# A change to a kernel

A Trainium2 kernel in raw Bass for eight cores. Each change is traced through the code before it is run; then its result is given, and at the end why.

## The inputs

From the reference program:

~~~python
kernel_name = 'mk_sandwich_d1_jaxref_1024_f8de48'
def setup_inputs(seed: int = 0):
    np.random.seed(seed)
    _w = jnp.asarray
    def _L0_attn_setup():
        import math
        import jax, jax.numpy as jnp
        import numpy as np
        NUM_HEAD = 16
        BLOCK_SIZE = 2048
        def get_slopes(n):
            def pow2(n):
                start = 2 ** (-2 ** (-(math.log2(n) - 3)))
                return [start * start ** i for i in range(n)]
            if math.log2(n).is_integer():
                return pow2(n)
            c = 2 ** math.floor(math.log2(n))
            return pow2(c) + get_slopes(2 * c)[0::2][:n - c]
        key = jax.random.key(seed)
        ks = jax.random.split(key, 5)
        B, T, C = (4, 2048, 1024)
        x = jax.random.normal(ks[0], (B, T, C), dtype=jnp.float32)
        Wq = 0.02 * jax.random.normal(ks[1], (C, C), dtype=jnp.float32)
        Wk = 0.02 * jax.random.normal(ks[2], (C, C), dtype=jnp.float32)
        Wv = 0.02 * jax.random.normal(ks[3], (C, C), dtype=jnp.float32)
        Wo = 0.02 * jax.random.normal(ks[4], (C, C), dtype=jnp.float32)
        return {'x': x, 'Wq': Wq, 'Wk': Wk, 'Wv': Wv, 'Wo': Wo}
    _L0_attn_in = _L0_attn_setup()
    def _L0_ffn_setup():
        import jax, jax.numpy as jnp
        import numpy as np
        E = 8
        TOP_K = 2
        LN_EPS = 1e-05
        def _layernorm(x, g, b):
            mu = jnp.mean(x, axis=-1, keepdims=True)
            var = jnp.var(x, axis=-1, keepdims=True)
            return (x - mu) * jax.lax.rsqrt(var + LN_EPS) * g + b
        key = jax.random.key(seed)
        ks = jax.random.split(key, 4)
        B, T, H, HF = (4, 2048, 1024, 2048)
        s_in = 1.0 / np.sqrt(H)
        s_hid = 1.0 / np.sqrt(HF)
        return {'x': jax.random.normal(ks[0], (B, T, H), dtype=jnp.float32), 'ln_g': jnp.ones((H,), dtype=jnp.float32), 'ln_b': jnp.zeros((H,), dtype=jnp.float32), 'rW': jax.random.normal(ks[1], (H, E), dtype=jnp.float32) * s_in, 'rb': jnp.zeros((E,), dtype=jnp.float32), 'W1': jax.random.normal(ks[2], (E, H, HF), dtype=jnp.float32) * s_in, 'b1': jnp.zeros((E, HF), dtype=jnp.float32), 'W2': jax.random.normal(ks[3], (E, HF, H), dtype=jnp.float32) * s_hid, 'b2': jnp.zeros((E, H), dtype=jnp.float32)}
    _L0_ffn_in = _L0_ffn_setup()
    _d = {
        "L0_attn_x": _L0_attn_in["x"],
        "L0_attn_Wq": _L0_attn_in["Wq"],
        "L0_attn_Wk": _L0_attn_in["Wk"],
        "L0_attn_Wv": _L0_attn_in["Wv"],
        "L0_attn_Wo": _L0_attn_in["Wo"],
        "L0_ffn_ln_g": _L0_ffn_in["ln_g"],
        "L0_ffn_ln_b": _L0_ffn_in["ln_b"],
        "L0_ffn_rW": _L0_ffn_in["rW"],
        "L0_ffn_rb": _L0_ffn_in["rb"],
        "L0_ffn_W1": _L0_ffn_in["W1"],
        "L0_ffn_b1": _L0_ffn_in["b1"],
        "L0_ffn_W2": _L0_ffn_in["W2"],
        "L0_ffn_b2": _L0_ffn_in["b2"],
    }
    _x0 = _d["L0_attn_x"]
    _d["L0_attn_x"] = jax.random.normal(jax.random.fold_in(jax.random.key(seed), 1), (8, 2048, 1024), dtype=_x0.dtype)
    del _x0
    return _d
~~~

## The kernel

This version passes the check below. Parts that the changes do not touch are left out, as marked.

~~~python
import math
import contextlib
import numpy as np
import concourse.bass as bass
import concourse.mybir as mybir
from concourse.bass_utils import run_bass_kernel_spmd
F32 = mybir.dt.float32
BF16 = mybir.dt.bfloat16
U8 = mybir.dt.uint8
I32 = mybir.dt.int32
U32 = mybir.dt.uint32
AF = mybir.ActivationFunctionType
# ... lines 13 to 15 left out
NH = 16
HD = 64
E = 8
HF = 2048
EPS = 1e-5
# ... lines 21 to 27 stand in the diff
    m = {}
    col = 0
    for h in range(NH):
        qw = QW[h]
        for qb in range(T // qw):
            qe = qb * qw + qw - 1
            for kb in range(qe // 128 + 1):
                m[(h, qb, kb)] = col
                col += 1
# ... lines 37 to 58 stand in the diff
AR_OB = 155648
# ... lines 60 to 66 stand in the diff
        return [start * start ** i for i in range(m)]
    if math.log2(n).is_integer():
        return pow2(n)
    c = 2 ** math.floor(math.log2(n))
    return pow2(c) + _slopes(2 * c)[0::2][:n - c]
def build_core_program(T=2048):
    assert T == BLK
    TC = T // 128
    QC = T // 512
    NB = 23
    NCH = 4
    NTAB = E * NCH * 128
    FAR = 1 << 20
    ZROW = 520
    SLOTS = E * BLK
    nc = bass.Bass("TRN2", target_bir_lowering=False)
    x_in = nc.dram_tensor("x", [T, C], F32, kind="ExternalInput").ap()
    Wq = nc.dram_tensor("Wq", [C, C], F32, kind="ExternalInput").ap()
    Wk = nc.dram_tensor("Wk", [C, C], F32, kind="ExternalInput").ap()
    Wv = nc.dram_tensor("Wv", [C, C], F32, kind="ExternalInput").ap()
    Wo = nc.dram_tensor("Wo", [C, C], F32, kind="ExternalInput").ap()
    W1 = nc.dram_tensor("W1", [E, C, HF], F32, kind="ExternalInput").ap()
    W2 = nc.dram_tensor("W2", [E, HF, C], F32, kind="ExternalInput").ap()
    b2v = nc.dram_tensor("b2", [E, C], F32, kind="ExternalInput").ap()
    rWv = nc.dram_tensor("rW", [C, E], F32, kind="ExternalInput").ap()
    lgb = nc.dram_tensor("lgb", [128, 2 * CCH], F32, kind="ExternalInput").ap()
    b1r = nc.dram_tensor("b1r", [128, FCH * E], F32, kind="ExternalInput").ap()
    rbc = nc.dram_tensor("rbc", [128, E], F32, kind="ExternalInput").ap()
    amap, acols = _acol_map(T)
    alibi_in = nc.dram_tensor("alibi", [128, acols], F32, kind="ExternalInput").ap()
    nmask_in = nc.dram_tensor("nmask", [128, 128], BF16, kind="ExternalInput").ap()
    ident_in = nc.dram_tensor("ident", [128, 128], BF16, kind="ExternalInput").ap()
    tri_in = nc.dram_tensor("tri", [128, 256], BF16, kind="ExternalInput").ap()
    rtab_in = nc.dram_tensor("rtab", [128, RT_COLS], F32, kind="ExternalInput").ap()
# ... lines 101 to 107 stand in the diff
    w1rows = W1.rearrange("e c f -> (e c) f")
    w2d = nc.dram_tensor("w2d", [NTAB, 4096], BF16, kind="Internal").ap()
    steps = [(c, pi, kb) for c in range(QC) for pi in range(NH // 2) for kb in range(4 * c + 4)]
    S = len(steps)
    pair_end = {}
    for i, (c, pi, kb) in enumerate(steps):
        if kb == 4 * c + 3:
# ... lines 115 to 125 stand in the diff
        if n < 72:
# ... lines 127 to 141 stand in the diff
            n_kv += 1
            ev_no.append(n_kv)
    es = contextlib.ExitStack()
    with es:
        arena = es.enter_context(nc.sbuf_tensor("arena", [128, AR_TOTAL], U8))
        ar_base = nc.lookup_mloc(arena).addr
        def vt(name, shape, dtype, byte_off):
            return nc.alloc_sbuf_tensor_at(name, shape, dtype, offset=ar_base + byte_off)
        qT = [vt("qT%d" % i, [128, CCH * 512], BF16, AR_Q + i * 8192) for i in range(2)]
        kv_off = [AR_KV, AR_KV + KV_STEP, AR_KV + 2 * KV_STEP, AR_WP]
        kT = [vt("kT%d" % i, [128, CCH * 512], BF16, kv_off[i]) for i in range(QC)]
        vg = [vt("vg%d" % i, [128, 32 * RW], BF16, kv_off[i] + 8192) for i in range(QC)]
        lbr_s = vt("lbr_s", [128, CCH * 128], F32, kv_off[2])
        wp = [vt("wp%d" % i, [128, 4096], BF16, AR_WP + i * 8192) for i in range(6)]
        zTc = [vt("zTc%d" % i, [128, CCH * 512], BF16, off)
               for i, off in enumerate((AR_AT, AR_AT + 8192, AR_H, AR_X1))]
        xpp = vt("xpp", [128, 4096], F32, AR_XPP)
        z1pp = vt("z1pp", [128, 3072], BF16, AR_Z1)
# ... lines 160 to 167 stand in the diff
        zTl = vt("zTl", [128, 4 * C], BF16, AR_ZTL)
        zrow = vt("zrow", [128, 2 * ZROW], I32, AR_ZROW)
        zrowl = vt("zrowl", [128, 4 * ZROW], I32, AR_ZRL)
        hid = [vt("hid%d" % i, [128, FCH * 256], BF16, AR_HID + i * 8192) for i in range(2)]
# ... lines 172 to 177 stand in the diff
        accT = [vt("accT%d" % i, [128, 4 * C], F32, AR_RING + i * 16384) for i in range(4)]
        x1T = [vt("x1T%d" % i, [128, 4 * C], F32, AR_RING + 65536 + i * 16384) for i in range(4)]
        lgb_s = es.enter_context(nc.sbuf_tensor("lgb_s", [128, 2 * CCH], F32))
        rbc_s = es.enter_context(nc.sbuf_tensor("rbc_s", [128, E], F32))
        ident_s = es.enter_context(nc.sbuf_tensor("ident_s", [128, 128], BF16))
        tri_s = es.enter_context(nc.sbuf_tensor("tri_s", [128, 256], BF16))
        rtab_s = es.enter_context(nc.sbuf_tensor("rtab_s", [128, RT_COLS], F32))
        idtab_s = es.enter_context(nc.sbuf_tensor("idtab_s", [128, 17], I32))
        rW_s = es.enter_context(nc.sbuf_tensor("rW_s", [128, CCH * E], F32))
        rWg_s = es.enter_context(nc.sbuf_tensor("rWg_s", [128, CCH * E], BF16))
        b2_s = es.enter_context(nc.sbuf_tensor("b2_s", [8, C], BF16))
# ... lines 189 to 199 stand in the diff
        lgS = es.enter_context(nc.sbuf_tensor("lgS", [128, 4 * 64], F32))
        mskS = es.enter_context(nc.sbuf_tensor("mskS", [128, TC * 16], BF16))
# ... lines 202 to 214 stand in the diff
        PBT = [ps[:, i * 512:(i + 1) * 512].bitcast(BF16) for i in range(8)]
# ... lines 216 to 222 stand in the diff
        s_z3out, s_z3in = sem("s_z3_store"), sem("s_z3_load")
        s_x1st = [sem("s_x1_store0"), sem("s_x1_store1")]
        s_accst = [sem("s_acc_store0"), sem("s_acc_store1")]
        s_pc = [sem("s_precast%d" % i) for i in range(4)]
        s_zi, s_zs = sem("s_zero_rows"), [sem("s_zscatter%d" % i) for i in range(6)]
        s_zg = [sem("s_zg0"), sem("s_zg1")]
        s_b1 = sem("s_b1_of_block")
        s_first = [sem("s_first%d" % i) for i in range(8)]
        s_ring = [sem("s_ring%d" % i) for i in range(16)]
        s_sca = [sem("s_scatter0"), sem("s_scatter1")]
        s_accl = [sem("s_acc_load%d" % i) for i in range(8)]
        s_x1l = [sem("s_x1_load%d" % i) for i in range(4)]
        s_y = sem("s_y_store")
        s_init, s_st0, s_rs0, s_z0 = sem("s_init"), sem("s_st0"), sem("s_rs0"), sem("s_z0")
# ... lines 237 to 245 stand in the diff
        s_mask, s_wd, s_rank, s_slot = sem("s_mask8"), sem("s_wdense"), sem("s_rank"), sem("s_slot")
        s_wT, s_wTc, s_b2, s_d8, s_cnt = sem("s_wT"), sem("s_wTc"), sem("s_b2mix"), sem("s_acc0"), sem("s_count")
        s_rb, s_rbr, s_rwg, s_zin = sem("s_rbias"), sem("s_rbias_done"), sem("s_rwg"), sem("s_zero_init")
        s_tab, s_tz, s_zTev, s_meta = sem("s_tables"), sem("s_tz"), sem("s_zTev"), sem("s_meta")
        s_h, s_gelu, s_w2r, s_o, s_ev = sem("s_h"), sem("s_gelu"), sem("s_w2_read"), sem("s_o"), sem("s_evict")
        s_fst, s_frs, s_ftmp, s_fout = sem("s_fst"), sem("s_frs"), sem("s_ftmp"), sem("s_fout")
        block = es.enter_context(nc.Block())
        def pair_rows(dram, tc, lo, hi):
            return dram[tc * 128:(tc + 2) * 128, lo:hi].rearrange("(two p) c -> p two c", p=128)
        def two(tile, lo):
            return tile[:, lo:lo + 2048].rearrange("p (two q) -> p two q", two=2)
# ... lines 257 to 266 left out
        def st(t, lo, hi):
            return st3[:, t * 40 + lo:t * 40 + hi]
        def zrow_slot(t):
            if t < T_HID:
# ... lines 271 to 286 stand in the diff
            for p in range(2, TC // 2):
                e.wait_ge(s_z0, 2 * p - 2)
                if p >= 4:
# ... lines 290 to 292 left out
            e.wait_ge(s_zin, 1)
            e.dma_start(out=zsd[SLOTS:SLOTS + 128, :], in_=zrow_slot(1)).then_inc(s_zi, 16)
# ... lines 295 to 297 left out
            def x0_in(t):
                i, k = tile_sem(t)
                if t < 2:
                    e.wait_ge(s_z3out, 16)
# ... lines 302 to 327 stand in the diff
                    e.wait_ge(s_x1st[t % 2], 16 * (t // 2))
                e.dma_start(out=x1d[t * 128:(t + 1) * 128, :], in_=x1_slot(t)).then_inc(s_x1st[t % 2], 16)
            def acc_out(t):
                e.wait_ge(s_d8, t + 1)
                if t >= 2:
                    e.wait_ge(s_accst[t % 2], 16 * (t // 2))
                e.dma_start(out=accd[t * 128:(t + 1) * 128, :], in_=x1_slot(t)).then_inc(s_accst[t % 2], 16)
# ... lines 335 to 346 stand in the diff
                if i == 200:
                    e.wait_ge(s_mm, 96)
                    for t in range(T_HID, TC):
                        x0_in(t)
                for t in range(T_HID):
                    if i == it_at[t] + 9:
                        x1_out(t)
                    if i == it_at[t] + 24:
                        acc_out(t)
                    if 2 <= t and i == it_at[t - 2] + 28:
                        x0_in(t)
            for i in range(4, 8):
                e.wait_ge(s_pv, 2 * S)
# ... lines 360 to 382 left out
        def precast(e, n):
# ... lines 384 to 386 left out
            dst = chunk_view(w2d, n).rearrange("p (fc h) -> p fc h", fc=4)
            src = W2[e_, j * 512:(j + 1) * 512, :].rearrange("(fc p) h -> p fc h", p=128)
            e.dma_start(out=dst, in_=src).then_inc(s_pc[n % 4], 16)
# ... lines 390 to 423 left out
        def pool_program(e):
# ... lines 425 to 430 left out
            e.dma_start(out=rW_s[:, :].rearrange("p (cc e) -> p cc e", cc=CCH),
                        in_=rWv.rearrange("(cc p) e -> p cc e", p=128)).then_inc(s_small, 16)
            e.dma_start(out=b2_s[:, :], in_=b2v[:, :]).then_inc(s_small, 16)
# ... lines 434 to 438 left out
            def zscatter(t):
# ... lines 440 to 442 left out
                for k in range(2):
                    e.indirect_dma_start(
                        out=zsd[:, :],
                        out_offset=bass.IndirectOffsetOnAxis(ap=slotI[:, 2 * t + k:2 * t + k + 1], axis=0),
                        in_=zrow_slot(t), in_offset=None).then_inc(s_zs[i], 16)
# ... lines 448 to 452 left out
            for i in range(N_SLOT):
# ... lines 454 to 457 left out
                if i == S + 2:
                    e.wait_ge(s_pv, 2 * S)
# ... lines 460 to 471 left out
            for i in range(4):
                e.wait_ge(s_pc[i], 16 * E)
            e.wait_ge(s_tab, 1)
            gather_z(e, 0)
            e.wait_ge(s_pv, 2 * S)
# ... lines 477 to 480 left out
            for i in range(2):
                e.wait_ge(s_x1st[i], 16 * (TC // 2))
                e.wait_ge(s_accst[i], 16 * (TC // 2))
            for i in range(4, 8):
                gather_w2(e, 1, i, last_row2)
            for b in range(NB):
                if b >= 1:
                    scatter_o(e, b - 1, 1)
                if b + 2 < NB:
                    gather_z(e, b + 2)
                    e.wait_ge(s_h, FCH * (b + 1))
# ... lines 492 to 494 left out
                if b + 2 < NB:
                    for i in range(4, 8):
                        if i < 7:
                            e.wait_ge(s_w2r, 3 * b + i - 3)
                        else:
                            e.wait_ge(s_o, 2 * b + 2)
# ... lines 501 to 507 stand in the diff
                if tc >= 2:
                    e.wait_ge(s_ev0, tc - 1)
                for cc in range(CCH):
                    ins = e.transpose(PT[tc % 2][:, cc * 128:(cc + 1) * 128],
                                      z1[:, cc * 128:(cc + 1) * 128], ident_s[:, :])
# ... lines 513 to 515 left out
            e.wait_ge(s_small, 32)
            e.wait_ge(s_rwg, 1)
            for cc in range(CCH):
                ins = e.matmul(PB[4][:, 0:E], lbr_s[:, cc * 128:(cc + 1) * 128],
                               rW_s[:, cc * E:(cc + 1) * E], start=(cc == 0), stop=(cc == CCH - 1))
            ins.then_inc(s_rb, 1)
            def proj_mm(n, cc, bank):
                kind, c, r = group(n)
                zt = zTc[min(c, 2)]
                if kind < 2:
                    lw = wp[2 * kind + r // 4][:, cc * 512 + (r % 4) * 128:cc * 512 + (r % 4) * 128 + 128]
# ... lines 527 to 530 left out
                return e.matmul(PB[bank], lw, mv, start=(cc == 0), stop=(cc == CCH - 1))
            for n in range(48):
                kind, c, r = group(n)
                if kind == 0 and r == 0:
# ... lines 535 to 537 left out
                if c == 0 and r % 4 == 0:
                    e.wait_ge(s_w[2 * kind + r // 4], 16)
                if n >= 6:
                    wait_evict(e, n - 6)
                for cc in range(CCH):
# ... lines 543 to 546 left out
                if n >= 16 and n % 4 == 2:
                    transpose0(8 + (n - 16) // 4)
# ... lines 549 to 562 stand in the diff
                for cc in range(4 * (k % 2), 4 * (k % 2) + 4):
                    ins = proj_mm(n, cc, half_bank(n))
                if k % 2 == 1:
                    ins.then_inc(s_mm, 1)
            def scores(i):
                c, pi, kb = steps[i]
                lo = max(0, kb - 4 * c) * 128
                for h in range(2):
# ... lines 571 to 574 left out
                    kc = pi * 512 + kb % 4 * 128
                    ins = e.matmul(PB[2 * (i % 2) + h][:, lo:512],
                                   kT[kb // 4][r0:r0 + 64, kc:kc + 128],
                                   qT[c % 2][r0:r0 + 64, pi * 512 + lo:pi * 512 + 512],
                                   start=True, stop=(kb < 4 * c), tile_position=tile)
                    if kb < 4 * c:
                        ins.then_inc(s_sc, 1)
                if kb >= 4 * c:
                    for h in range(2):
                        e.matmul(PB[2 * (i % 2) + h][:, lo:lo + 128], ident_s[:, :], nmask_s[:, :],
                                 start=False, stop=True).then_inc(s_sc, 1)
            def weighted(i):
                c, pi, kb = steps[i]
                g = c * 8 + pi
                lo = max(0, kb - 4 * c) * 128
                for h in range(2):
                    e.wait_ge(s_ex, 2 * i + h + 1)
# ... lines 592 to 600 stand in the diff
                    if t == 0:
# ... lines 602 to 618 stand in the diff
                    lw = TrAttn[(t // 4) % 2][:, cc * 512 + (t % 4) * 128:cc * 512 + (t % 4) * 128 + 128]
                    for cs in range(2):
                        ins = e.matmul(PB[b + cs], lw, wo[cs][:, cc * 512:cc * 512 + 512],
                                       start=(cc == 0), stop=(cc == CCH - 1))
                if q == 3:
                    ins.then_inc(s_wo, 1)
            def turn(t):
                e.wait_ge(s_x1, t + 1)
                e.wait_ge(s_zp, t + 1)
                for cc in range(CCH):
                    ins = e.transpose(PBT[bank_of(t)][:, cc * 128:(cc + 1) * 128],
                                      zrow_slot(t)[:, cc * 64:(cc + 1) * 64].bitcast(BF16), ident_s[:, :])
                ins.then_inc(s_tr3, 1)
            def logits(t):
                e.wait_ge(s_zTr, t + 1)
                for cc in range(CCH):
                    ins = e.matmul(PB[bank_of(t)][:, 0:E], zTr_slot(t)[:, cc * 128:(cc + 1) * 128],
                                   rWg_s[:, cc * E:(cc + 1) * E],
                                   start=(cc == 0), stop=(cc == CCH - 1))
                ins.then_inc(s_lg, 1)
            def rank(t):
                b = bank_of(t)
                e.wait_ge(s_wd, t + 1)
                e.matmul(PB[b][:, 0:8], tri_s[:, 0:128], mskS[:, t * 16:t * 16 + 8],
                         start=True, stop=False)
                e.matmul(PB[b][:, 0:8], tri_s[:, 128:256], macS[:, t * 8:t * 8 + 8],
                         start=False, stop=True)
                e.transpose(PBT[b][0:8, 512:640], mskS[:, t * 16 + 8:t * 16 + 16],
                            ident_s[:, :]).then_inc(s_rank, 1)
# ... lines 648 to 655 stand in the diff
                    ins = e.matmul(PB[bank_of(t) + hs], wT_s[0:8, :], b2_s[0:8, hs * 512:(hs + 1) * 512],
                                   start=True, stop=True)
                ins.then_inc(s_b2, 1)
# ... lines 659 to 665 stand in the diff
                        out_proj(t, i - it_at[t])
                    if i == it_at[t] + 14:
                        turn(t)
                    if i == it_at[t] + 16:
                        logits(t)
                    if i == it_at[t] + 20:
                        rank(t)
                    if i == it_at[t] + 22:
# ... lines 674 to 704 left out
            for b in range(NB):
# ... lines 706 to 725 left out
                e.wait_ge(s_gelu, FCH * (b + 1))
                for h in range(2):
                    if b > 0:
                        e.wait_ge(s_ev, 2 * (b - 1) + h + 1)
                    for fc in range(FCH):
# ... lines 731 to 736 left out
                        for hs in range(2):
                            o = (fc % 4) * 1024 + hs * 512
                            ins = e.matmul(PB[2 * h + hs], hid[b % 2][:, fc * 256 + h * 128:fc * 256 + h * 128 + 128],
                                           ring[slot][:, o:o + 512],
                                           start=(fc == 0), stop=(fc == FCH - 1))
# ... lines 742 to 744 left out
        def rsqrt_rows(e, st):
            e.activation(st[:, 14:15], st[:, 13:14], AF.Ln, bias=epsv[:, 0:1], scale=1.0)
            e.drain()
# ... lines 748 to 761 stand in the diff
                evict_q(n, n % 6)
                if n in (1, 3):
# ... lines 764 to 769 stand in the diff
                for h in range(2):
                    e.wait_ge(s_sc, 2 * i + h + 1)
                    if i >= 4:
                        e.wait_ge(s_pv, 2 * (i - 4) + h + 1)
                    qw = QW[2 * pi + h]
                    for a in range(lo // qw * qw, 512, qw):
                        a0 = max(lo, a)
                        ac = amap[(2 * pi + h, (c * 512 + a) // qw, kb)]
                        ins = e.activation(slab[i % 4][:, h * 512 + a0:h * 512 + a + qw],
                                           PB[2 * (i % 2) + h][:, a0:a + qw], AF.Exp,
                                           bias=alibi_s[:, ac:ac + 1], scale=0.125)
# ... lines 781 to 800 left out
            def turned(t):
                e.wait_ge(s_tr3, t + 1)
                e.copy(zTr_slot(t), PBT[bank_of(t)][:, :]).then_inc(s_zTr, 1)
            for i in range(N_SLOT):
                if i < S:
                    exps(i)
                for t in range(T_HID):
                    if i == it_at[t] + 6:
                        rstd1(t)
                    if i == it_at[t] + 10:
                        rstd2(t)
                    if i == it_at[t] + 12:
                        rstd3(t)
                    if i == it_at[t] + 18:
# ... lines 815 to 822 stand in the diff
                if T_HID <= k - 1 < TC:
                    rstd2(k - 1)
# ... lines 825 to 830 left out
            for b in range(NB):
# ... lines 832 to 834 left out
                for fc in range(FCH):
                    e.wait_ge(s_h, FCH * b + fc + 1)
                    e.activation(hid[b % 2][:, fc * 256:(fc + 1) * 256], PB[4 + fc % 2][:, 0:256], AF.Gelu,
# ... lines 838 to 857 left out
        def tables(e):
# ... lines 859 to 903 left out
            e.tensor_scalar(zidx[:, :], tb[:, 520:520 + 2 * NB], rtab_s[:, 113:114], None, ALU.add)
            e.tensor_scalar(v3, ebS[:, :], 7.0, None, ALU.min)
            e.drain()
            e.tensor_tensor(ehot[:, :].rearrange("p (b e) -> p b e", e=8), bc(tb, 616, 616 + NB, 8),
# ... lines 908 to 912 left out
            v4 = tb[:, 664:664 + NB]
            e.tensor_scalar(same, same, float(FAR), None, ALU.mult)
            e.drain()
            e.scalar_tensor_tensor(v4, v3, float(C), same, ALU.mult, ALU.add)
            e.scalar_tensor_tensor(v3, v3, float(NCH * 128), same, ALU.mult, ALU.add)
            e.drain()
            e.tensor_tensor(widx1[:, :].rearrange("p (b j) -> p b j", j=CCH), bc(tb, 664, 664 + NB, CCH),
                            bc_mid(rtab_s, 120, 120 + CCH, NB), ALU.add)
            e.tensor_tensor(widx[:, :].rearrange("p (b j) -> p b j", j=NCH), bc(tb, 616, 616 + NB, NCH),
                            bc_mid(rtab_s, 114, 114 + NCH, NB), ALU.add)
            return e.drain()
# ... lines 924 to 937 stand in the diff
                e.wait_ge(s_x[(tc // 2) % 2], 16 * (tc // 4 + 1))
                row_stats(e, xb, sp).then_inc(s_st0, 1)
# ... lines 940 to 944 left out
            def evac0(tc):
                e.wait_ge(s_tr0, tc + 1)
                dst = zTc[tc // 4][:, :].rearrange(
                    "p (cc t) -> p cc t", cc=CCH)[:, :, (tc % 4) * 128:(tc % 4) * 128 + 128]
                e.tensor_copy(dst, PT[tc % 2][:, 0:1024].rearrange(
                    "p (cc q) -> p cc q", cc=CCH)).then_inc(s_ev0, 1)
# ... lines 951 to 953 left out
            norm0(2)
            evac0(1)
# ... lines 956 to 961 stand in the diff
            e.tensor_copy(lbr_s[:, :].rearrange("p (cc q) -> p cc q", q=128), bc(lgb_s, CCH, 2 * CCH, 128))
            e.drain().then_inc(s_rwg, 1)
            e.wait_ge(s_rb, 1)
            e.tensor_add(rbc_s[:, :], rbc_s[:, :], PB[4][:, 0:E])
            e.drain().then_inc(s_rbr, 1)
            def evict_kv(n, bank):
                kind, c, r = group(n)
                e.wait_ge(s_mm, n + 1)
                if kind == 1:
# ... lines 971 to 981 stand in the diff
            norm0(6)
            evac0(4)
# ... lines 984 to 987 left out
            for n in range(16, 48):
                evict_kv(n, n % 6)
                if n % 4 == 0:
                    norm0(8 + (n - 16) // 4)
                if n % 4 == 3:
# ... lines 993 to 1019 stand in the diff
                e.bn_stats(st(t, 0, 6), PB[b])
                e.bn_stats(st(t, 6, 12), PB[b + 1])
# ... lines 1022 to 1115 left out
            for i in range(N_SLOT):
                if i in evict_at:
                    evict(evict_at[i])
                if i in recip_at:
                    recip(recip_at[i])
                if i in norm_at:
                    normalise(norm_at[i])
                for t in range(T_HID):
                    if i == it_at[t] + 4:
                        d1(t)
                    if i == it_at[t] + 8:
                        d2(t)
                    if i == it_at[t] + 11:
                        d4(t)
                    if i == it_at[t] + 13:
                        d6(t)
                    if i == it_at[t] + 15:
                        d3(t)
                    if i == it_at[t] + 17:
                        d5(t)
                    if i == it_at[t] + 19:
                        d7(t)
                    if i == it_at[t] + 21:
                        slots(t)
                    if i == it_at[t] + 23:
# ... lines 1141 to 1151 stand in the diff
                if T_HID <= k - 1 < TC:
                    d2(k - 1)
# ... lines 1154 to 1160 left out
                    d7(k - 3)
                if T_HID <= k - 4 < TC:
                    slots(k - 4)
# ... lines 1164 to 1169 stand in the diff
                e.wait_ge(s_tz, b + 1)
                if b >= 2:
                    e.wait_ge(s_h, FCH * (b - 1))
                for cc in range(CCH):
                    e.tensor_scalar(zT[b % 2][:, cc * 256:(cc + 1) * 256],
                                    PT[cc // 4][:, (cc % 4) * 256:(cc % 4) * 256 + 256],
                                    lgb_s[:, cc:cc + 1], lgb_s[:, CCH + cc:CCH + cc + 1],
                                    ALU.mult, ALU.add)
                e.drain().then_inc(s_zTev, 1)
                e.tensor_tensor(b1x[:, :].rearrange("p (f e) -> p f e", e=E),
                                b1_s[:, :].rearrange("p (f e) -> p f e", e=E),
                                bc_mid(ehot, b * E, (b + 1) * E, FCH), ALU.mult)
# ... lines 1182 to 1184 left out
                e.tensor_reduce(b1g[b % 2][:, :], b1x[:, :].rearrange("p (f e) -> p f e", e=E),
                                AX, ALU.add).then_inc(s_b1, 1)
                zf = zg[b % 2][:, :].rearrange("p (h r) -> p h r", h=2)[:, :, 512:517].bitcast(F32)
                w1_, w2_ = wv[:, 4 * b:4 * b + 2], wv[:, 4 * b + 2:4 * b + 4]
                e.scalar_tensor_tensor(w1_, zf[:, :, 1:2].squeeze(2), ebS[:, b:b + 1], zf[:, :, 3:4].squeeze(2),
# ... lines 1190 to 1242 left out
    for (h, qb, kb), col in amap.items():
# ... lines 1244 to 1277 left out
def kernel(L0_attn_x, L0_attn_Wq, L0_attn_Wk, L0_attn_Wv, L0_attn_Wo,
           L0_ffn_ln_g, L0_ffn_ln_b, L0_ffn_rW, L0_ffn_rb, L0_ffn_W1,
           L0_ffn_b1, L0_ffn_W2, L0_ffn_b2):
    T = 2048
# ... lines 1282 to 1285 left out
    lgb = np.ascontiguousarray(np.concatenate([lg, lb], axis=1))
    b1rr = np.ascontiguousarray(
        np.asarray(L0_ffn_b1, np.float32).reshape(E, FCH, 128).transpose(2, 1, 0).reshape(128, FCH * E))
    rbc = np.ascontiguousarray(np.broadcast_to(np.asarray(L0_ffn_rb, np.float32), (128, E)))
# ... lines 1290 to 1307 left out
~~~

## The check

Each version is built for the chip and then run in the instruction-level simulator with its race detector on. The run must end, and the outputs must be finite and agree with the reference within bounds. A version can fail by a data race, a semaphore race, a deadlock, NaN or inf, wrong values, a read of memory that it has not written, or a refusal by the build. The simulator fills memory that was never written with NaN and refuses most reads of bytes that still belong to an earlier tile.

## Change 1, to the kernel above

~~~diff
--- before.py
+++ after.py
@@ -21,7 +21,7 @@
 BLK = 2048
 CCH = C // 128
 FCH = HF // 128
-RW = 130
+RW = 192
 RT_COLS = 128
 QW = [128, 128, 256, 256] + [512] * 12
 def _acol_map(T):
@@ -37,22 +37,21 @@
     return m, col
 AR_Q = 0
 AR_KV = 16384
-KV_STEP = 16512
-AR_WP = 65920
-AR_H = 115072
-AR_P = 123264
-AR_AT = 131456
-AR_WO = 147840
-AR_STG = 164224
-AR_BCR = 176512
-AR_X1 = 180608
-AR_ZTR = 188800
-AR_ZROW = 190848
+KV_STEP = 20480
+AR_WP = 77824
+AR_H = 126976
+AR_P = 135168
+AR_AT = 143360
+AR_WO = 159744
+AR_STG = 176128
+AR_X1 = 184320
+AR_ZTR = 192512
+AR_ZROW = 194560
 AR_XPP = AR_WO
 AR_Z1 = AR_STG
 AR_X1L = AR_WP + 32768
 AR_ZTL = AR_H
-AR_ZRL = AR_STG
+AR_ZRL = AR_WP + 20480
 AR_RING = 0
 AR_HID = 131072
 AR_ZT = 147456
@@ -60,7 +59,8 @@
 AR_ZG = 163840
 AR_TB = 172544
 AR_STF = 176640
-AR_TOTAL = 195008
+AR_TAB = AR_X1
+AR_TOTAL = 198720
 def _slopes(n):
     def pow2(m):
         start = 2 ** (-(2 ** (-(math.log2(m) - 3))))
@@ -101,7 +101,6 @@
     idtab_in = nc.dram_tensor("idtab", [128, 17], I32, kind="ExternalInput").ap()
     y_out = nc.dram_tensor("y", [T, C], F32, kind="ExternalOutput").ap()
     zt3d = nc.dram_tensor("zt3d", [128, CCH * 512], BF16, kind="Internal").ap()
-    recd = nc.dram_tensor("recd", [QC * 8, 1024], F32, kind="Internal").ap()
     x1d = nc.dram_tensor("x1d", [T, C], F32, kind="Internal").ap()
     accd = nc.dram_tensor("accd", [T + 128, C], F32, kind="Internal").ap()
     zsd = nc.dram_tensor("zsd", [SLOTS + 128, ZROW], I32, kind="Internal").ap()
@@ -115,11 +114,11 @@
             pair_end[i] = c * 8 + pi
     NPAIR = QC * 8
     T_HID = 12
-    it_at = [46 + 24 * t for t in range(T_HID)]
+    it_at = [37 + 24 * t for t in range(T_HID)]
     N_SLOT = it_at[-1] + 26
     evict_at = {i + 2: g for i, g in pair_end.items()}
-    recip_at = {i + 7: g for i, g in pair_end.items()}
-    norm_at = {i + 13: g for i, g in pair_end.items()}
+    recip_at = {i + 3: g for i, g in pair_end.items()}
+    norm_at = {i + 5: g for i, g in pair_end.items()}
     def group(n):
         if n < 48:
             return n // 16, n % 16 // 8, n % 8
@@ -127,15 +126,17 @@
             return (n - 40) // 8 % 3, 2, n % 8
         return (n - 72) // 8, 3, n % 8
     def half_slot(k):
-        if k < 40:
+        if k < 36:
             return k
         if k < 48:
-            return 56 + k - 40
-        return 104 + 24 * ((k - 48) // 12) + (k - 48) % 12
+            return 47 + k - 36
+        return 95 + 24 * ((k - 48) // 12) + (k - 48) % 12
     half_at = {half_slot(k): k for k in range(96)}
+    def by_act(n):
+        return group(n)[0] == 0 or 48 <= n < 66
     ev_no, n_q, n_kv = [], 0, 0
     for n in range(96):
-        if group(n)[0] == 0:
+        if by_act(n):
             n_q += 1
             ev_no.append(n_q)
         else:
@@ -160,8 +161,8 @@
         slab = [vt("slab%d" % i, [128, 1024], BF16, AR_P + i * 2048) for i in range(4)]
         TrAttn = [vt("TrAttn%d" % i, [128, CCH * 512], BF16, AR_AT + i * 8192) for i in range(2)]
         wo = [vt("wo%d" % i, [128, 4096], BF16, AR_WO + i * 8192) for i in range(2)]
-        stg = [vt("stg%d" % i, [128, 1024], F32, AR_STG + i * 4096) for i in range(3)]
-        bcR = [vt("bcR%d" % i, [128, 512], F32, AR_BCR + i * 2048) for i in range(2)]
+        num = [vt("num%d" % i, [128, 512], F32, AR_STG + i * 4096) for i in range(2)]
+        den = [vt("den%d" % i, [128, 512], F32, AR_STG + i * 4096 + 2048) for i in range(2)]
         x1_t = vt("x1t", [128, 2 * C], F32, AR_X1)
         x1_l = vt("x1l", [128, 4 * C], F32, AR_X1L)
         zTr = vt("zTr", [128, C], BF16, AR_ZTR)
@@ -172,6 +173,15 @@
         zT = [vt("zT%d" % i, [128, CCH * 256], BF16, AR_ZT + i * 4096) for i in range(2)]
         ob = [vt("ob%d" % i, [128, C], F32, AR_OB + i * 4096) for i in range(2)]
         zg = [vt("zg%d" % i, [128, 2 * ZROW], I32, AR_ZG + i * 8 * ZROW) for i in range(2)]
+        ebS = vt("ebS", [128, NB], F32, AR_TAB + 0)
+        zidx = vt("zidx", [128, 2 * NB], I32, AR_TAB + 96)
+        widx1 = vt("widx1", [128, CCH * NB], I32, AR_TAB + 288)
+        widx = vt("widx", [128, NCH * NB], I32, AR_TAB + 1024)
+        tokI = vt("tokI", [128, 2 * NB], I32, AR_TAB + 1408)
+        wv = vt("wv", [128, 4 * NB], F32, AR_TAB + 1600)
+        wsum = vt("wsum", [128, 2 * NB], F32, AR_TAB + 1984)
+        b1x = vt("b1x", [128, FCH * E], F32, AR_TAB + 2176)
+        ehot = vt("ehot", [128, NB * E], F32, AR_TAB + 2688)
         tb = vt("tb", [128, 1024], F32, AR_TB)
         stF = vt("stF", [128, TC * 24], F32, AR_STF)
         ring = [vt("ring%d" % i, [128, 4096], BF16, AR_RING + i * 8192) for i in range(16)]
@@ -189,11 +199,7 @@
         wT_s = es.enter_context(nc.sbuf_tensor("wT_s", [8, 128], BF16))
         alibi_s = es.enter_context(nc.sbuf_tensor("alibi_s", [128, acols], F32))
         nmask_s = es.enter_context(nc.sbuf_tensor("nmask_s", [128, 128], BF16))
-        rcin = [es.enter_context(nc.sbuf_tensor("rcin%d" % i, [128, 8], F32)) for i in range(2)]
-        rcout = [es.enter_context(nc.sbuf_tensor("rcout%d" % i, [128, 8], F32)) for i in range(2)]
         b1_s = es.enter_context(nc.sbuf_tensor("b1_s", [128, FCH * E], F32))
-        b1x = es.enter_context(nc.sbuf_tensor("b1x", [128, FCH * E], F32))
-        ehot = es.enter_context(nc.sbuf_tensor("ehot", [128, NB * E], F32))
         b1g = [es.enter_context(nc.sbuf_tensor("b1g%d" % i, [128, FCH], F32)) for i in range(2)]
         stP = es.enter_context(nc.sbuf_tensor("stP", [128, 128], F32))
         st3 = es.enter_context(nc.sbuf_tensor("st3", [128, TC * 40], F32))
@@ -202,13 +208,6 @@
         macS = es.enter_context(nc.sbuf_tensor("macS", [128, (TC + 1) * 8], BF16))
         slotF = es.enter_context(nc.sbuf_tensor("slotF", [128, TC * 2], F32))
         slotI = es.enter_context(nc.sbuf_tensor("slotI", [128, TC * 2], I32))
-        ebS = es.enter_context(nc.sbuf_tensor("ebS", [128, NB], F32))
-        zidx = es.enter_context(nc.sbuf_tensor("zidx", [128, 2 * NB], I32))
-        widx1 = es.enter_context(nc.sbuf_tensor("widx1", [128, CCH * NB], I32))
-        widx = es.enter_context(nc.sbuf_tensor("widx", [128, NCH * NB], I32))
-        tokI = es.enter_context(nc.sbuf_tensor("tokI", [128, 2 * NB], I32))
-        wv = es.enter_context(nc.sbuf_tensor("wv", [128, 4 * NB], F32))
-        wsum = es.enter_context(nc.sbuf_tensor("wsum", [128, 2 * NB], F32))
         epsv = es.enter_context(nc.sbuf_tensor("epsv", [128, 1], F32))
         ps = es.enter_context(nc.psum_tensor("ps", [128, 8 * 512], F32))
         PB = [ps[:, i * 512:(i + 1) * 512] for i in range(8)]
@@ -216,7 +215,7 @@
         PT = [PBT[6], PBT[7]]
         def sem(name):
             return es.enter_context(nc.semaphore(name))
-        s_const, s_small = sem("s_const"), sem("s_small")
+        s_const, s_small, s_id = sem("s_const"), sem("s_small"), sem("s_ident")
         s_x = [sem("s_xa_load"), sem("s_xb_load")]
         s_w = [sem("s_w%d" % i) for i in range(8)]
         s_x0 = [sem("s_x0_load%d" % i) for i in range(6)]
@@ -237,9 +236,7 @@
         s_tr0, s_ev0 = sem("s_tr0"), sem("s_ev0")
         s_mm, s_evq, s_evk = sem("s_proj"), sem("s_evict_q"), sem("s_evict_kv")
         s_sc, s_ex, s_pv, s_stg = sem("s_score"), sem("s_exp"), sem("s_pv"), sem("s_stage")
-        s_dl = [sem("s_den_move0"), sem("s_den_move1")]
-        s_rcp, s_ml = sem("s_recip"), sem("s_attn")
-        s_rs, s_bcl = [sem("s_rec_store0"), sem("s_rec_store1")], [sem("s_rec_bcast0"), sem("s_rec_bcast1")]
+        s_ml = sem("s_attn")
         s_wo, s_e1, s_st1, s_a1, s_x1, s_st2 = sem("s_wo"), sem("s_wo_evict"), sem("s_st1"), sem("s_rstd1"), sem("s_x1"), sem("s_st2")
         s_a2, s_d3, s_a3, s_d3b, s_zp = sem("s_rstd2"), sem("s_var3"), sem("s_rstd3"), sem("s_zscale"), sem("s_zp")
         s_tr3, s_zTr, s_lg, s_d5, s_a5 = sem("s_tr3"), sem("s_zTr"), sem("s_logit"), sem("s_top2"), sem("s_exp2")
@@ -271,16 +268,22 @@
                 return zrow[:, (t % 2) * ZROW:(t % 2) * ZROW + ZROW]
             return zrowl[:, (t - T_HID) * ZROW:(t - T_HID + 1) * ZROW]
         def wait_evict(e, n):
-            e.wait_ge(s_evq if group(n)[0] == 0 else s_evk, ev_no[n])
+            e.wait_ge(s_evq if by_act(n) else s_evk, ev_no[n])
+        def v_of(c, r):
+            o = (r % 4 * 8 + r // 4 * 4) * RW
+            return vg[c][:, o:o + 4 * RW].rearrange("p (j h d) -> p j h d", h=3, d=64)[:, :, 0:3:2, :]
+        def v_ones(c):
+            return vg[c][:, :].rearrange("p (n r) -> p n r", r=RW)[:, :, 64:128]
         def chunk_view(dram, n):
             return dram[n * 128:(n + 1) * 128, :]
         def ring_of(b, i):
             return (b * 8 + i) % 16
         def sp_program(e):
+            e.dma_start(out=ident_s[:, :], in_=ident_in[:, :]).then_inc(s_id, 16)
             for p in range(2):
                 e.dma_start(out=two(xpp, (p % 2) * 2048),
                             in_=pair_rows(x_in, 2 * p, 0, C)).then_inc(s_x[p % 2], 16)
-            for dst, src in ((ident_s, ident_in), (lgb_s, lgb), (rbc_s, rbc), (alibi_s, alibi_in),
+            for dst, src in ((lgb_s, lgb), (rbc_s, rbc), (alibi_s, alibi_in),
                              (nmask_s, nmask_in), (tri_s, tri_in), (b1_s, b1r), (rtab_s, rtab_in),
                              (idtab_s, idtab_in)):
                 e.dma_start(out=dst[:, :], in_=src[:, :]).then_inc(s_const, 16)
@@ -302,26 +305,6 @@
                 elif t < T_HID:
                     e.wait_ge(s_accst[t % 2], 16 * (t // 2))
                 e.dma_start(out=x1_slot(t), in_=x_in[t * 128:(t + 1) * 128, :]).then_inc(s_x0[i], 16)
-            def den_move(g):
-                e.wait_ge(s_stg, 2 * g + 2)
-                if g >= 2:
-                    e.wait_ge(s_rcp, g - 1)
-                e.dma_start(out=rcin[g % 2][0:64, :], in_=stg[g % 3][64:65, 0:512].rearrange(
-                    "o (p q) -> o p q", q=8)).then_inc(s_dl[g % 2], 16)
-                e.dma_start(out=rcin[g % 2][64:128, :], in_=stg[g % 3][63:64, 512:1024].rearrange(
-                    "o (p q) -> o p q", q=8)).then_inc(s_dl[g % 2], 16)
-            def rec_out(g):
-                e.wait_ge(s_rcp, g + 1)
-                e.dma_start(out=recd[g:g + 1, :].rearrange("o (p q) -> (o p) q", q=8),
-                            in_=rcout[g % 2][:, :]).then_inc(s_rs[g % 2], 16)
-            def rec_in(g):
-                e.wait_ge(s_rs[g % 2], 16 * (g // 2 + 1))
-                if g >= 2:
-                    e.wait_ge(s_ml, 2 * (g - 1))
-                for h in range(2):
-                    e.dma_start(out=bcR[g % 2][h * 64:h * 64 + 64, :],
-                                in_=recd[g:g + 1, h * 512:h * 512 + 512].to_broadcast([64, 512])
-                                ).then_inc(s_bcl[g % 2], 16)
             def x1_out(t):
                 e.wait_ge(s_x1, t + 1)
                 if t >= 2:
@@ -335,12 +318,7 @@
             x0_in(0)
             x0_in(1)
             for i in range(N_SLOT):
-                if i in evict_at:
-                    den_move(evict_at[i])
-                if i in recip_at:
-                    rec_out(recip_at[i])
-                    rec_in(recip_at[i])
-                if i == 66:
+                if i == 60:
                     e.wait_ge(s_z3out, 16)
                     e.wait_ge(s_mm, 72)
                     e.dma_start(out=zTc[2][:, :], in_=zt3d[:, :]).then_inc(s_z3in, 16)
@@ -501,7 +479,7 @@
                         gather_w2(e, b + 2, i, last_row2)
             scatter_o(e, NB - 1, 1)
         def pe_program(e):
-            e.wait_ge(s_const, 16 * 9)
+            e.wait_ge(s_id, 16)
             def transpose0(tc):
                 z1 = z1pp[:, (tc % 3) * 1024:(tc % 3) * 1024 + 1024]
                 e.wait_ge(s_z0, tc + 1)
@@ -549,14 +527,15 @@
             e.wait_ge(s_evq, ev_no[15])
             e.wait_ge(s_evk, ev_no[47])
             e.wait_ge(s_ev0, TC)
+            e.wait_ge(s_const, 16 * 8)
             def half_bank(n):
-                return 6 + n % 2 if n < 68 else 7
+                return 6 + n % 2 if n < 66 else 7
             def proj_half(k, i):
                 n = 48 + k // 2
                 if k % 2 == 0:
                     if n >= 50:
-                        wait_evict(e, n - 2 if n < 68 else n - 1)
-                    if n >= 68:
+                        wait_evict(e, n - 2 if n < 66 else n - 1)
+                    if n >= 66:
                         e.wait_ge(s_x1, 1 + max(t for t in range(T_HID) if it_at[t] < i))
                     if n == 72:
                         e.wait_ge(s_z3in, 16)
@@ -592,9 +571,7 @@
                     if kb == 0 and g >= 1:
                         e.wait_ge(s_stg, 2 * (g - 1) + h + 1)
                     v0 = (kb % 4 * 8 + pi) * RW
-                    stat = vg[kb // 4][:, v0:v0 + 65] if h == 0 else vg[kb // 4][:, v0 + 1:v0 + 129]
-                    mtop = 65 if h == 0 else 128
-                    e.matmul(PB[4 + h][0:mtop, lo:512], stat, slab[i % 4][:, h * 512 + lo:h * 512 + 512],
+                    e.matmul(PB[4 + h][:, lo:512], vg[kb // 4][:, v0 + 64 * h:v0 + 64 * h + 128], slab[i % 4][:, h * 512 + lo:h * 512 + 512],
                              start=(kb == 0), stop=(kb == 4 * c + 3)).then_inc(s_pv, 1)
             def out_proj(t, q):
                 if q == 0:
@@ -602,17 +579,17 @@
                         e.wait_ge(s_w[6], 16)
                         e.wait_ge(s_w[7], 16)
                     if t % 4 == 0:
-                        e.wait_ge(s_ml, 16 * (t // 4 + 1))
+                        e.wait_ge(s_ml, 8 * (t // 4 + 1))
                     if 1 <= t <= T_HID - 1:
                         e.wait_ge(s_d8, t)
                     if t == TC - 1:
                         e.wait_ge(s_d8, T_HID)
                     if t < T_HID:
-                        for n in range(66, 96):
-                            if n in (66, 67) or half_slot(2 * (n - 48) + 1) < it_at[t]:
+                        for n in range(64, 96):
+                            if n in (64, 65) or half_slot(2 * (n - 48) + 1) < it_at[t]:
                                 last = n
                         if t == 0:
-                            wait_evict(e, 66)
+                            wait_evict(e, 64)
                         wait_evict(e, last)
                 b = bank_of(t)
                 for cc in range(2 * q, 2 * q + 2):
@@ -648,8 +625,8 @@
             def b2_mix(t):
                 e.wait_ge(s_slot, t + 1)
                 if t < T_HID:
-                    for n in range(66, 96):
-                        if n in (66, 67) or half_slot(2 * (n - 48) + 1) < it_at[t] + 22:
+                    for n in range(64, 96):
+                        if n in (64, 65) or half_slot(2 * (n - 48) + 1) < it_at[t] + 22:
                             last = n
                     wait_evict(e, last)
                 for hs in range(2):
@@ -659,7 +636,9 @@
             for i in range(N_SLOT):
                 if i < S:
                     scores(i)
-                if 2 <= i < S + 2:
+                if 2 <= i < S + 2 and steps[i - 2][2] > 0:
+                    if steps[i - 2][2] == 1:
+                        weighted(i - 3)
                     weighted(i - 2)
                 for t in range(T_HID):
                     if it_at[t] <= i < it_at[t] + 4:
@@ -748,14 +727,18 @@
             return e.activation(st[:, 15:16], st[:, 14:15], AF.Exp, bias=0.0, scale=-0.5)
         def act_program(e):
             e.wait_ge(s_init, 1)
-            e.wait_ge(s_const, 16 * 9)
             def rstd0(tc):
                 e.wait_ge(s_st0, tc + 1)
                 rsqrt_rows(e, stP[:, (tc % 2) * 64:(tc % 2) * 64 + 18]).then_inc(s_rs0, 1)
             def evict_q(n, bank):
                 kind, c, r = group(n)
                 e.wait_ge(s_mm, n + 1)
-                e.copy(qT[c % 2][:, r * 512:(r + 1) * 512], PB[bank]).then_inc(s_evq, 1)
+                if kind == 2:
+                    e.copy(v_of(c, r), PB[bank].rearrange(
+                        "p (j h d) -> p j h d", h=2, d=64)).then_inc(s_evq, 1)
+                else:
+                    dst = qT[c % 2] if kind == 0 else kT[c]
+                    e.copy(dst[:, r * 512:(r + 1) * 512], PB[bank]).then_inc(s_evq, 1)
             for tc in range(6):
                 rstd0(tc)
             for n in range(16):
@@ -764,6 +747,7 @@
                     rstd0(6 + n // 2)
             for tc in range(8, TC):
                 rstd0(tc)
+            e.wait_ge(s_const, 16 * 8)
             def exps(i):
                 c, pi, kb = steps[i]
                 lo = max(0, kb - 4 * c) * 128
@@ -815,8 +799,8 @@
                         exp_top2(t)
                 if i in half_at and half_at[i] % 2 == 1:
                     n = 48 + half_at[i] // 2
-                    if group(n)[0] == 0:
-                        evict_q(n, 6 + n % 2 if n < 68 else 7)
+                    if by_act(n):
+                        evict_q(n, 6 + n % 2 if n < 66 else 7)
             for k in range(T_HID, TC + 3):
                 if k < TC:
                     rstd1(k)
@@ -924,14 +908,10 @@
         def dve_program(e):
             e.memset(epsv[:, :], EPS)
             for c in range(QC - 1):
-                e.memset(vg[c][:, :].rearrange("p (n r) -> p n r", r=RW)[:, :, 64:65], 1.0)
+                e.memset(v_ones(c), 1.0)
             e.memset(macS[:, 0:8], 0.0)
             e.memset(zrow[:, :].bitcast(F32), 0.0)
             e.drain().then_inc(s_init, 1)
-            e.wait_ge(s_const, 16 * 9)
-            e.memset(zrow_slot(1)[:, 513:515].bitcast(F32), -1.0)
-            e.tensor_copy(zrow_slot(1)[:, 512:513], idtab_s[:, 16:17])
-            e.drain().then_inc(s_zin, 1)
             def norm0(tc):
                 xb = xpp[:, (tc % 4) * 1024:(tc % 4) * 1024 + 1024]
                 sp = stP[:, (tc % 2) * 64:(tc % 2) * 64 + 18]
@@ -956,6 +936,10 @@
             norm0(3)
             evac0(2)
             evac0(3)
+            e.wait_ge(s_const, 16 * 8)
+            e.memset(zrow_slot(1)[:, 513:515].bitcast(F32), -1.0)
+            e.tensor_copy(zrow_slot(1)[:, 512:513], idtab_s[:, 16:17])
+            e.drain().then_inc(s_zin, 1)
             e.wait_ge(s_small, 32)
             e.tensor_tensor(rWg_s[:, :].rearrange("p (cc e) -> p cc e", e=E),
                             rW_s[:, :].rearrange("p (cc e) -> p cc e", e=E), bc(lgb_s, 0, CCH, E), ALU.mult)
@@ -971,11 +955,9 @@
                     e.tensor_copy(kT[c][:, r * 512:(r + 1) * 512], PB[bank]).then_inc(s_evk, 1)
                 else:
                     if c == QC - 1 and r == 0:
-                        e.memset(vg[c][:, :].rearrange("p (n r) -> p n r", r=RW)[:, :, 64:65], 1.0)
+                        e.memset(v_ones(c), 1.0)
                         e.drain()
-                    o = (r % 4 * 8 + r // 4 * 4) * RW
-                    v4 = vg[c][:, o:o + 4 * RW].rearrange("p (j h d) -> p j h d", h=2, d=65)
-                    e.tensor_copy(v4[:, :, :, 0:64], PB[bank].rearrange(
+                    e.tensor_copy(v_of(c, r), PB[bank].rearrange(
                         "p (j h d) -> p j h d", h=2, d=64)).then_inc(s_evk, 1)
             norm0(4)
             norm0(5)
@@ -993,27 +975,22 @@
                     evac0(8 + (n - 16) // 4)
             def evict(g):
                 i = max(k for k in pair_end if pair_end[k] == g)
-                if g >= 3:
-                    e.wait_ge(s_ml, 2 * (g - 2))
                 e.wait_ge(s_pv, 2 * i + 1)
-                e.tensor_copy(stg[g % 3][0:65, 0:512], PB[4][0:65, :]).then_inc(s_stg, 1)
+                e.tensor_copy(num[g % 2][0:64, :], PB[4][0:64, :])
+                e.tensor_copy(den[g % 2][0:64, :], PB[4][64:128, :]).then_inc(s_stg, 1)
                 e.wait_ge(s_pv, 2 * i + 2)
-                e.tensor_copy(stg[g % 3][:, 512:1024], PB[5]).then_inc(s_stg, 1)
+                e.tensor_copy(num[g % 2][64:128, :], PB[5][64:128, :])
+                e.tensor_copy(den[g % 2][64:128, :], PB[5][0:64, :]).then_inc(s_stg, 1)
             def recip(g):
-                e.wait_ge(s_dl[g % 2], 32 * (g // 2 + 1))
-                if g >= 2:
-                    e.wait_ge(s_rs[g % 2], 16 * (g // 2))
-                e.reciprocal(rcout[g % 2][:, :], rcin[g % 2][:, :]).then_inc(s_rcp, 1)
+                e.drain()
+                e.reciprocal(den[g % 2][:, :], den[g % 2][:, :])
             def normalise(g):
-                e.wait_ge(s_bcl[g % 2], 32 * (g // 2 + 1))
                 c, pi = g // 8, g % 8
                 if c >= 2 and pi == 0:
                     e.wait_ge(s_wo, 4 * (c - 1))
                 e.drain()
-                for h in range(2):
-                    e.tensor_mul(TrAttn[c % 2][h * 64:h * 64 + 64, pi * 512:(pi + 1) * 512],
-                                 stg[g % 3][h * 64:h * 64 + 64, h * 512:h * 512 + 512],
-                                 bcR[g % 2][h * 64:h * 64 + 64, :]).then_inc(s_ml, 1)
+                e.tensor_mul(TrAttn[c % 2][:, pi * 512:(pi + 1) * 512], num[g % 2][:, :],
+                             den[g % 2][:, :]).then_inc(s_ml, 1)
             def d1(t):
                 b = bank_of(t)
                 e.wait_ge(s_wo, t + 1)
@@ -1141,11 +1118,8 @@
                         d8(t)
                 if i in half_at and half_at[i] % 2 == 1:
                     n = 48 + half_at[i] // 2
-                    if group(n)[0] > 0:
-                        evict_kv(n, 6 + n % 2 if n < 68 else 7)
-            for g in range(NPAIR):
-                if g not in [norm_at[i] for i in norm_at if i < N_SLOT]:
-                    normalise(g)
+                    if not by_act(n):
+                        evict_kv(n, 6 + n % 2 if n < 66 else 7)
             for k in range(T_HID, TC + 6):
                 if k < TC:
                     d1(k)
@@ -1164,6 +1138,7 @@
                 if T_HID <= k - 5 < TC - 1:
                     d8(k - 5)
             e.wait_ge(s_cnt, 1)
+            e.wait_ge(s_accst[0], 16 * (T_HID // 2))
             tables(e).then_inc(s_tab, 1)
             d8(TC - 1)
             def affine(b):
~~~

### Trace

1. The hunks, in order.
 - `RW` 130→192; `KV_STEP` 20480; arena offsets move, `AR_BCR` goes, `AR_ZRL` moves into wp, `AR_TAB = AR_X1`, total 198720.
 - `recd` dropped. `it_at` 46→37; `recip_at` i+3, `norm_at` i+5; `half_slot` shifted; `by_act` gives ACT the evictions of n 48..65.
 - `stg`/`bcR` become `num`/`den`; the expert tables become arena views.
 - `s_id` new; `s_dl`, `s_rcp`, `s_rs`, `s_bcl` gone.
 - SP loads ident first, loses the reciprocal round trip, reloads `zTc[2]` at i == 60.
 - PE: later s_const wait, bank split at 66, deferred kb 0, 128-wide stationary, new s_ml counts.
 - ACT and DVE: new evictions, recip, normalise; `s_zin` later; `tables` waits on `s_accst[0]`.

2. Arena. kT is 8192 bytes and vg 32*192*2 = 12288, so 20480 per step; 16384+3*20480 = 77824 = `AR_WP`. Six wp end at 126976 = `AR_H`, then P 135168, AT 143360, WO 159744, STG 176128, X1 184320, ZTR 192512, ZROW 194560, +4160 = 198720. Nothing collides unintentionally. Separate tensors come to 64+32+256+512+512+68+256+128+2048+256+3584 (896 alibi columns)+256+512+128+512+2560+1024+512+272+128+128+4 = 13752, so 212472 bytes, against about 208 KiB usable (the Trainium skill's SBUF page). Padding to 32 bytes adds 72. It fits, with little to spare.

3. Does vg[3], now reaching AR_WP+20480 and so half of wp2, destroy live weights? wp2 is Wk for r 0..3, last read at n = 83. The memset in `evict_kv` comes at n = 88 after `e.wait_ge(s_mm, n + 1)` = 89. kT[3] overlays wp0, last read at n = 75, and is written from n = 80. Closed.

4. zrowl at 98304..106624 lies in wp2/wp3. Tail rows t >= 12 follow out_proj(t) on PE, after n = 95 (slot 95+72+11 = 178). Ring slots 8..11 end at 98304; slots 12..15 are loaded by `gather_w2(e, 1, i, ...)` after all eight stores on each `s_accst`. The gather of zsd between depends on the scatters; its wait is in omitted lines. No printed conflict.

5. Tables over x1_t slot 0: 2688+736 = 3424 < 4096. Could an acc store still read them? Even tiles 0..10 make six stores, and `e.wait_ge(s_accst[0], 16 * (T_HID // 2))` = 96 covers the sixth. acc_out(12) itself waits for 96 before issuing, so no other increment meets it. Tile 11 uses slot 1.

6. FFN overlays. `tb` now covers parts of wo[1] and num; zg covers wo; hid covers half of zTl. `tables` sits after `s_cnt`, whose producer is in omitted lines; gather_z(0) follows `s_tab`, and hid is written after s_h, later in the PE stream than the logits.

7. Stationary. An entry is [V0 | ones | V1]. h = 0 takes columns 0..127: rows 0..63 numerator, 64..127 denominator. h = 1 takes 64..191: rows 0..63 denominator, 64..127 numerator. `evict` copies PB4[0:64] to num[0:64], PB4[64:128] to den[0:64], PB5[64:128] to num[64:128], PB5[0:64] to den[64:128]. That matches. Starts 0 and 64 are quadrant-aligned. `v_of` takes thirds 0 and 2, `v_ones` the middle; every byte read is written.

8. Is PB4 released before the num copy has read it? s_stg is on the following den copy; the Trainium skill's PSUM page gives VectorE a strict FIFO, and the num copy precedes it. Only DVE consumes num, behind drains.

9. Are num/den reused too early, the s_ml wait being removed? c = 0, g = 0 ends at step 3: evict slot 5, recip 6, normalise 8. g = 1: evict 9 (other buffer), recip 10 with a drain. g = 2 evicts at 13, after that drain. Reciprocal after evict and multiply after reciprocal each have `e.drain()`. Larger c only widens the spacing. Last: step 319, evict 321, recip 322, normalise 324 < N_SLOT = 301+26 = 327, so the removed leftover loop had no work to do.

10. s_ml is now one per pair; 8 pairs per c; out_proj waits 8, 16, 24, 32. c = 0 finishes at slot 36, out_proj(0) at 37. For c = 2, normalise(16) falls at slot 112 and waits s_wo >= 4, which out_proj(3) gives at PE slot 112. Does PE need DVE first? Its kb 0 product for step 108 is at slot 111 and needs evict(16) at DVE slot 109; out_proj(3) needs d8(2) at 108. No cycle. c = 3: slot 212 against PE 208.

11. Deferred products: step kb 0 is issued at its slot+3, before kb 1; every pair has at least four steps, so none is lost. exps(i) needs product i-4, issued by PE slot i-1 at the latest, after scores(i-1), which precedes exps(i). No deadlock; slab reuse remains guarded.

12. Evictions. ACT counts n 0..15, then 48..79; `ev_no` uses the same `by_act`. n = 66 shares bank 7 with 65 and waits n-1. out_proj(0) waits 64 and then 65 (slot 35 < 37). n 66..71 run in slots 47..58, n = 72 at 95: offsets +10..+21 of a window, guarded by s_x1. qT[0] is overwritten from n = 64, slot 33, after scores(31). kT[2] and vg[2] precede ACT's later s_ex increments, so PE is ordered whatever the omitted waits say.

13. SP at i == 60: s_mm 72 arrives at PE slot 58, and n = 72 waits s_z3in. The constants list has eight entries, and every printed wait is 16*8. PE uses ident behind s_id; alibi, nmask and lgb_s are read after the full count. `s_zin` fires after evac0(3), and SP waits for it behind x loads that norm0 frees; the DVE wait needs only DMAs SP issued earlier. Closed.

14. Weighing: no fault is certain or shown as possible. The riskiest access is the reuse of num/den without the old `s_ml` wait, and of PB4/PB5 behind two copies, closed by `e.drain()` in `recip` and the den copy's `.then_inc(s_stg, 1)`. The remaining doubt is the narrow SBUF space and the omitted waits. The forecast is a pass.

Verdict before the run: it passes the check (chance of passing: 77 in 100).

### Result

The version passed the check. It also gave the right result on a Trainium2 chip.

## Why change 1 passed

A near version deadlocked:

~~~text
DeadlockException: Deadlock detected!
simulate(): machine quiescent with 5 timeline(s) still parked — deadlock:
  Core 0: PE waits for DVE, DVE waits for PE.
  Core 0: PE is stuck at I-3333 (EventSemaphore, just before kernel.py:619): s_wdense (Sem209) is 2 and must be >= 3. DVE I-15428 (Drain, just before kernel.py:1077) would add 1, but comes 22 instructions after I-15406, where DVE is stuck; 13 more instructions would add to it.
  Core 0: DVE is stuck at I-15406 (EventSemaphore, just before kernel.py:992): s_wo (Sem192) is 3 and must be >= 4. PE I-3432 (Matmult, kernel.py:598) would add 1, but comes 99 instructions after I-3333, where PE is stuck; 12 more instructions would add to it.
[cut]
~~~

From that version to this one (the hunks that bear on the fault; 7 others are left out):

~~~diff
--- before.py
+++ after.py
@@ -115,5 +115,5 @@
     NPAIR = QC * 8
     T_HID = 12
-    it_at = [46 + 24 * t for t in range(T_HID)]
+    it_at = [37 + 24 * t for t in range(T_HID)]
     N_SLOT = it_at[-1] + 26
     evict_at = {i + 2: g for i, g in pair_end.items()}
~~~

The tight place is `e.wait_ge(s_wo, 4 * (c - 1))` in `normalise`, a DVE wait on PE work that itself waits on DVE.

Pair 16 ends at step 107, so with `norm_at` at i + 5 `normalise(16)` runs in DVE slot 112 and needs `s_wo` >= 4, the increment of `out_proj(3)`. With `it_at = [37 + 24 * t ...]` that increment comes in PE slot 109 + 3 = 112. Before it PE needs `d7(2)` (DVE slot 104, for `rank(2)` in slot 105), `d8(2)` (108) and `evict(16)` (109), all ahead of slot 112 in DVE's order.

The near version kept 46. `out_proj(3)` then ended in PE slot 121, behind `rank(2)` in slot 94 + 20 = 114. That waits for `d7(2)` in DVE slot 113, behind the parked slot 112. The message says the same: PE wants `s_wdense` 3 and has 2; DVE at I-15406 wants `s_wo` 4 and has 3; the missing add, I-15428, comes 22 instructions later.

The first kernel paired 46 with i + 13: `normalise(16)` in slot 120, after `d7(2)` in 113. The rule comes from the code and the message: two in-order streams must not each wait for an add queued behind the other's wait.

The trace in hindsight. The forecast was right. Step 10 decided it: it set `normalise(16)` in slot 112 against `out_proj(3)` in PE slot 112 and found no cycle. It tested `evict(16)` and `d8(2)` but left out `rank(2)`, the wait that parked in the near version; recounted, that one needs DVE slot 104, also before 112. Its c = 3 pair, 212 against 208, holds; with 46 the latter would be 217.

Step 14 placed the main risk in the `num`/`den` reuse, while the near run points to the schedule that step 10 checked.

The pass settles the space doubt of step 2. Steps 4, 5, 6 and 12 leaned in part on left-out lines, such as the slot mapping, the scatter wait and the producer of `s_cnt`.

To carry over. When a change moves one engine's work to other slots of a hand-made schedule, place each cross-engine wait in both in-order streams, and check that everything the producer must first receive from the waiting engine stands before that wait.
